# A change to a kernel

A Trainium2 kernel in raw Bass. Each change is traced through the code before it is run; then its result is given, and at the end why.

## The inputs

From the reference program:

~~~python
kernel_name = 'mk_prb_d1_jaxref_r2_9d93a5'
~~~

The reference program's inputs, by name, type and shape:

~~~text
L0_attn_x: float32 [2, 4096, 512]
L0_attn_A_ssm: float32 [512, 16]
L0_attn_B_ssm: float32 [512, 16]
L0_attn_C_ssm: float32 [512, 16]
L0_attn_D_ssm: float32 [512]
L0_attn_scale1: float32 [512]
L0_attn_scale2: float32 [512]
L0_attn_w1: float32 [512, 2048]
L0_attn_b1: float32 [2048]
L0_attn_w2: float32 [2048, 512]
L0_attn_b2: float32 [512]
L0_ffn_w_gate: float32 [1408, 512]
L0_ffn_w_up: float32 [1408, 512]
L0_ffn_w_down: float32 [512, 1408]
~~~

## The kernel

This version passes the check below. Parts that the changes do not touch are left out, as marked.

~~~python
from contextlib import ExitStack
import concourse.bass as bass
from concourse import mybir
ALU = mybir.AluOpType
ACT = mybir.ActivationFunctionType
F32 = mybir.dt.float32
F32R = mybir.dt.float32r
I32 = mybir.dt.int32
AX = mybir.AxisListType.X
P = 128
TOK = 8192
NT = TOK // P
D = 512
# ... lines 14 to 16 left out
NST = 16
# ... lines 18 to 22 left out
S0 = 112
PRE0 = 180
BIG = 4194304.0
FLOOR = 1.5 * BIG
SHRINK = 1.0 - 1.5 * 2.0 ** -22
MAGIC = float(0x5F3759DF)
C_ID, C_DT, C_J, C_MASK, C_IOTA, C_N = 0, 128, 144, 145, 149, 278
E0, LAM, TH, OM, CF, CC, A8, NL = range(8)
PASSES = ((0, 0), (0, 1), (1, 0))
HEAD = ([("w", i) for i in range(22)] + [("x", 0)] + [("w", i) for i in range(22, 27)] + [("h", 0)]
        + [("w", 27), ("w", 28), ("h", 1), ("w", 29), ("x", 1)] + [("w", i) for i in range(30, 34)])
NJ = len(HEAD)
JOBS = list(HEAD)
# ... lines 36 to 39 left out
JOF = {job: m for m, job in enumerate(JOBS)}
# ... lines 41 to 50 left out
def turns(s):
    h = h_jobs(s - 1)[0]
    x = h_jobs(s - 2)[1]
    return [m for m in (h, x) if m is not None]
TURNS = list(range(NJ)) + [m for s in range(NSTEP + 2) for m in turns(s)]
TPOS = {m: n + 1 for n, m in enumerate(TURNS)}
PLAN = [("bn", t) for t in range(16)]
for _b in range(8):
    PLAN += [("uw", t) for t in range(8 * _b, 8 * _b + 8)]
    if _b < 6:
        PLAN += [("bn", t) for t in range(8 * _b + 16, 8 * _b + 24)]
    elif _b == 6:
# ... lines 63 to 73 stand in the diff
        return 512
    return CW[(i - 22) // 4] if kind == "w" else CW[i % 3]
def build(nc, x, A, B, C, Dv, sc1, sc2, w1, b1, w2, b2, wg, wu, wd, cst, out):
    xt = x.rearrange("b (c t) d -> (b c) t d", t=P)
    ot = out.rearrange("b (c t) d -> (b c) t d", t=P)
    r_U = nc.dram_tensor("r_U", [32, P, NT, 16], F32, kind="Internal").ap()
    r_Y = nc.dram_tensor("r_Y", [16, P, P * 16], F32, kind="Internal").ap()
    r_Z = nc.dram_tensor("r_Z", [NT, P, D], F32, kind="Internal").ap()
# ... lines 82 to 88 stand in the diff
        def sem(name):
            return ctx.enter_context(nc.semaphore(name))
        def sems(name, n):
# ... lines 92 to 98 stand in the diff
        rst = sbt(ctx, "rst", [P, 8, 2, 8])
        rtmp = sbt(ctx, "rtmp", [P, 2, 16])
        a128 = sbt(ctx, "a128", [P, 2 * NV])
        actx = ExitStack()
        Wd = [sbt(actx, f"Wd{h}", [P, 11, D], F32R) for h in range(2)]
# ... lines 104 to 107 left out
        qa = sbt(actx, "qa", [P, 3, 512])
        qb = sbt(actx, "qb", [P, 2, 512])
        qs = sbt(actx, "qs", [P, 4, 2, 32])
# ... lines 111 to 115 left out
        px = sbt(pctx, "px", [P, 4, D])
        kctx = ExitStack()
        kI = sbt(kctx, "kI", [P, P + 1])
# ... lines 119 to 130 stand in the diff
        sctx = ExitStack()
        base_ssm = nc.sbuf_base
        sU = sbt(sctx, "sU", [P, NT, 16])
        sUc = sbt(sctx, "sUc", [P, 2, 2, 8, NT])
        sT = sbt(sctx, "sT", [P, 2, 2, 4, P])
        sV = sbt(sctx, "sV", [P, 2, 4, 2, NST])
# ... lines 137 to 163 left out
        yl0 = sbt(mctx, "yl0", [P, D])
        zl = sbt(mctx, "zl", [P, D])
        b2r = sbt(mctx, "b2r", [P, D])
# ... lines 167 to 170 left out
        PB, ACC = [bank[7], bank[4]], bank[0:4]
        mctx.close()
        s_mx, s_sc, s_rc, s_rw, s_pa, s_ab = sem("mx"), sem("sc"), sem("rc"), sem("rw"), sem("pa"), sem("ab")
        s_t, s_q, s_ph, s_tr, s_hi, s_lo, s_src = (
            sem("t"), sem("q"), sem("ph"), sem("tr"), sem("hi"), sem("lo"), sem("src"))
# ... lines 176 to 182 stand in the diff
            sem("whi"), sem("wlo"), sem("xn"), sem("x1"), sem("sq"), sem("r2"), sem("hs0"))
        s_hs, s_hhi, s_hlo, s_zx0, s_zx1 = sem("hs"), sem("hhi"), sem("hlo"), sem("zx0"), sem("zx1")
# ... lines 185 to 192 stand in the diff
        def slot(t):
            return 0 if t < 4 else t % 2
# ... lines 195 to 207 left out
        def job_dst(m):
            kind, i = JOBS[m]
            if kind == "w":
                return w_dst(i)
# ... lines 212 to 217 stand in the diff
        def blk(ap):
            return ap.rearrange("p (b k) -> p b k", k=16)
        def bc(ap, nb):
            return ap.unsqueeze(2).to_broadcast([P, nb, 16])
        def col(v):
            return v.rearrange("(g p) -> p g", p=P)
# ... lines 224 to 227 left out
        def sync_program(e):
            def load_w(m):
                if m >= NJ or HEAD[m][0] == "h":
                    return
                kind, i = HEAD[m]
                n = job_width(m)
                if m >= 4:
                    e.wait_ge(s_pa, m - 3)
                e.dma_start(xin[:, m % 4, 0:n], w_src(i) if kind == "w" else xt[i]).then_inc(d_xin[NLOAD[m] % 4], 16)
            def px_load(n):
                if n >= len(LOADS):
                    return
                if n >= 4:
# ... lines 241 to 262 stand in the diff
            def u_out(t):
                if t % 8 == 7:
                    b = t // 8
                    e.wait_ge(s_uw, t + 1)
                    e.dma_start(r_U[:, :, 8 * b:8 * b + 8, :].rearrange("g t c k -> t g (c k)"),
                                ub[:].rearrange("p g c k -> p g (c k)")).then_inc(d_uo, 16)
            def u_load(v):
                if v:
                    e.wait_ge(s_uc, v)
                else:
                    e.wait_ge(d_uo, 16 * 8)
                e.dma_start(sU[:], r_U[v]).then_inc(d_sU, 16)
            def first_channel(v, h):
# ... lines 276 to 284 stand in the diff
                    if v:
                        e.wait_ge(s_e, 2 * v)
                    else:
                        e.wait_ge(d_uo, 16 * 8)
                    for i in range(2):
                        e.dma_start(sV[:, h, :, i], bass.AP(r_V.tensor, NST * (first_channel(v, h) + 16 * i),
                                                            [[D * NST, P], [NST, 4], [1, NST]])).then_inc(d_sV[h], 16)
            def tw_load(v):
# ... lines 293 to 296 left out
                for h in range(2):
# ... lines 298 to 300 left out
                    for q in range(4):
                        e.dma_start(sW[32 * q:32 * q + 32, h, q % 2],
                                    bass.AP(r_W.tensor, NST * P * (first_channel(v, h) + q),
                                            [[16 * NST * P, 2], [P, NST], [1, P]])).then_inc(d_sW[h], 16)
# ... lines 305 to 320 left out
            def all_done():
                e.wait_ge(s_z, NT)
# ... lines 323 to 325 left out
                e.wait_ge(s_ph, LASTJ + 1)
                for i in range(4):
                    e.wait_ge(d_zo[i], 16 * (NT // 4))
            def vectors():
                ssm_done()
                e.dma_start(b2r[:], bass.AP(b2.tensor, 0, [[0, P], [1, D]])).then_inc(d_cv[0], 16)
# ... lines 332 to 383 left out
            def window(s):
# ... lines 385 to 399 left out
                if 0 <= k < 2 * NV:
# ... lines 401 to 403 left out
                    if k % 2:
# ... lines 405 to 407 left out
                        if v % 2:
                            e.wait_ge(s_yo, 2 * v + 2)
# ... lines 410 to 452 stand in the diff
                    vectors()
                    pre_load(0)
# ... lines 455 to 460 left out
            z_out(NT - 1)
            w_load(3)
            pre_load(5)
            for n in range(2, 16 * NB + 2):
# ... lines 465 to 472 left out
                step = f - 3 if b == 0 else f - 2
                if 0 <= step < 12:
                    prepare(4 * (b + 1) + step // 3, step % 3)
            for i in range(8):
                e.wait_ge(d_oo[i], 16 * (NT // 8))
        def tensor_program(e):
            def turn(m):
                nk = job_width(m) // P
                for k in range(nk):
                    if k == 0:
                        e.wait_ge(s_ph, m + 1)
# ... lines 484 to 487 left out
                    ins = e.matmul(TRB[:, k * P:(k + 1) * P], qa[:, m % 3, k * P:(k + 1) * P], ident,
                                   is_transpose=True, start=True, stop=True)
                    if k == nk - 1:
                        ins.then_inc(s_tr, 1)
            def gu_half(s, bi, part=range(KD)):
# ... lines 493 to 495 left out
                for k in part:
                    for p_, (xh, wh) in enumerate(PASSES):
                        if bi == 0 and k == 0 and p_ == 0:
                            e.wait_ge(s_lo, max(TPOS[JOF["x", i]], TPOS[WLAST]))
                            if s >= 2:
                                e.wait_ge(s_src, NSOURCE[JOF["h", s - 2]])
# ... lines 502 to 505 left out
            def down(s):
                i, c = s // 3, s % 3
                nk = CW[c] // P
                m = JOF["h", s]
                for k in range(nk):
                    for p_, (hh, wh) in enumerate(PASSES):
                        if k == 0 and p_ == 0:
                            e.wait_ge(s_lo, max(TPOS[m], TPOS[DLAST[c]]))
# ... lines 514 to 520 stand in the diff
                        if k == nk - 1 and p_ == 2:
                            ins.then_inc(s_dn, 1)
# ... lines 523 to 537 stand in the diff
                    for q in range(4):
                        ins = e.matmul(SSB[0][32 * q:32 * q + 32, P * h:P * h + P],
# ... lines 540 to 583 left out
            def h_turn(t):
# ... lines 585 to 591 left out
                elif t < 6:
                    e.wait_ge(s_z, NT)
# ... lines 594 to 596 left out
                for k in range(KD):
                    ins = e.matmul(T[:, k * P:(k + 1) * P], X[:, k * P:(k + 1) * P], ident,
                                   is_transpose=True, start=True, stop=True)
# ... lines 600 to 616 left out
            def mlp2(n):
# ... lines 618 to 621 left out
                if n == 0:
                    e.wait_ge(s_src, NSOURCE[JOF["h", NSTEP - 1]])
                for j in range(4):
                    if f == 0 and b:
                        e.wait_ge(s_o, 4 * (b - 1) + j + 1)
                    for p_, (gh, wh) in enumerate(PASSES):
# ... lines 628 to 631 left out
                    elif f == 15:
                        ins.then_inc(s_acc, 1)
            for m in range(NJ + 2):
                if m >= 2:
                    turn(m - 2)
                for p in range(3 * m - 75, 3 * m - 72):
                    if 0 <= p < 24:
# ... lines 639 to 645 stand in the diff
            for s in range(NSTEP + 1):
                window(s)
# ... lines 648 to 652 left out
            for n in range(2, 16 * NB + 2):
# ... lines 654 to 657 left out
                step = f - 3 if b == 0 else f - 2
# ... lines 659 to 661 left out
        def vector_program(e):
            n_rs = [0, 0]
            def rsqrt(which, s_step, v, y, t, s_end=None):
                def after():
                    e.wait_ge(s_step, n_rs[which])
                def done(ins):
                    ins.then_inc(s_step, 1)
                    n_rs[which] += 1
                def guess():
                    after()
                    done(e.tensor_scalar(y.bitcast(I32), v.bitcast(I32), -0.5, MAGIC, ALU.mult, ALU.add))
                def square():
                    after()
                    done(e.tensor_tensor(t, y, y, ALU.mult))
                def residue():
                    after()
                    done(e.scalar_tensor_tensor(t, t, -0.5, v, ALU.mult, ALU.mult))
                def better():
                    after()
                    done(e.scalar_tensor_tensor(y, t, 1.5, y, ALU.add, ALU.mult))
                def best():
                    after()
                    ins = e.scalar_tensor_tensor(y, t, 1.5, y, ALU.add, ALU.mult)
                    if s_end is None:
                        done(ins)
                    else:
                        ins.then_inc(s_end, 1)
                return [guess, square, residue, better, square, residue, better, square, residue, best]
            def h_mult(s):
                m, n = JOF["h", s], CW[s % 3]
                e.wait_ge(s_sg, s + 1)
                e.wait_ge(s_gu, s + 1)
                e.wait_ge(s_pa, m - 1)
                e.tensor_tensor(src[:, m % 2, 0:n], UB_[s % 2][:, 0:n], sg[:, 0:n], ALU.mult).then_inc(s_src, 1)
# ... lines 696 to 736 stand in the diff
                tin = TRB[:, 0:nk * P].rearrange("p (k c) -> p k c", c=P)
                e.wait_ge(s_hi, TPOS[m])
                e.tensor_tensor(lo, tin, hi.bitcast(F32), ALU.subtract).then_inc(s_lo, 1)
            def stats(t):
                n = LOADAT["bn", t]
                e.wait_ge(d_px[n % 4], 16 * (n // 4 + 1))
                if t >= 2:
                    e.wait_ge(s_ba, t - 1)
# ... lines 745 to 778 stand in the diff
                        px[:, n % 4].rearrange("p (s i j k) -> p i s j k", i=2, j=2, k=8)[:, i],
                        mv[:, t, 0:1], rst[:, b, 1, j:j + 1], ALU.subtract, ALU.mult)
                ins.then_inc(s_uw, 1)
            def kernel_heads():
                e.wait_ge(s_ka, 1)
                e.wait_ge(d_cs, 16)
                e.tensor_tensor(ks[:, LAM], ks[:, E0], cs[:, C_DT:C_DT + NST].unsqueeze(1).to_broadcast([P, 4, NST]),
                                ALU.mult).then_inc(s_kd, 1)
                e.wait_ge(s_kd, 1)
                e.tensor_scalar(ks[:, NL], ks[:, LAM], -1.0, None, ALU.mult).then_inc(s_kd, 1)
                e.wait_ge(s_ka, 2)
                e.tensor_scalar(ks[:, OM], ks[:, TH], 1.0, None, ALU.add).then_inc(s_kd, 1)
                e.wait_ge(s_kd, 3)
                e.tensor_tensor(ks[:, OM], ks[:, OM], ks[:, E0], ALU.mult).then_inc(s_kd, 1)
                e.wait_ge(s_kd, 4)
                e.reciprocal(ks[:, OM], ks[:, OM]).then_inc(s_kd, 1)
                e.wait_ge(s_kd, 5)
                e.scalar_tensor_tensor(ks[:, OM], ks[:, TH], 2.0, ks[:, OM], ALU.mult, ALU.mult).then_inc(s_kd, 1)
                e.wait_ge(s_kd, 6)
                e.wait_ge(d_kin[1], 16)
                e.tensor_tensor(ks[:, CF], ks[:, OM], kA[:, 1], ALU.mult).then_inc(s_kd, 1)
                e.wait_ge(s_kd, 7)
                e.wait_ge(d_kin[4], 16)
                e.tensor_tensor(ks[:, CF], ks[:, CF], kv[:, 1].unsqueeze(2).to_broadcast([P, 4, NST]), ALU.mult
                                ).then_inc(s_kd, 1)
                e.wait_ge(s_kd, 8)
                e.wait_ge(d_kin[2], 16)
                e.tensor_tensor(ks[:, CC], ks[:, CF], kA[:, 2], ALU.mult).then_inc(s_kd, 1)
                e.wait_ge(d_kin[3], 16)
                e.tensor_tensor(kv[:, 0], kv[:, 0], kv[:, 1], ALU.mult).then_inc(s_kd, 1)
                e.memset(kR[:], 0.0).then_inc(s_kd, 1)
            def ssm_scan(v, h):
# ... lines 811 to 814 left out
                else:
                    e.wait_ge(d_a128, 16 * 32)
                    e.wait_ge(d_uo, 16 * 8)
# ... lines 818 to 825 left out
            todo = []
            def window(s):
# ... lines 828 to 856 left out
                if x_ is not None:
                    x_norm(x_, (i + 1) % 4, lambda: e.wait_ge(d_xs[(i + 1) % 4], 16 * ((i + 1) // 4 + 1)))
                    front(x_)
                for n in plan_slice(s):
                    if not LATER[n]:
                        continue
                    kind, t = LATER[n]
                    if kind == "bn":
# ... lines 865 to 876 stand in the diff
                    hi, lo = Wp[f][0][:, r], Wp[f][1][:, r]
                    e.wait_ge(s_whi, n + 1)
                    e.tensor_tensor(lo, wst[:, n % 2], hi.bitcast(F32), ALU.subtract).then_inc(s_wlo, 1)
            def tile_add(t):
                X, Y = xl[slot(t)][:], yl[slot(t)][:]
                e.wait_ge(d_xl[t % 2], 16 * (t // 2 + 1))
                e.tensor_scalar(X, X, mv[:, t, 0:1], rst[:, t // 8, 0, t % 8:t % 8 + 1], ALU.subtract, ALU.mult
# ... lines 884 to 887 left out
            def tile_root(t):
# ... lines 889 to 891 left out
                e.tensor_scalar(vv, ss, 1.0 / D, 1e-6, ALU.mult, ALU.add).then_inc(s_r2, 1)
# ... lines 893 to 897 left out
                e.tensor_scalar(X, X, yy, None, ALU.mult).then_inc(s_hs0, 1)
            def tile_low(t):
# ... lines 900 to 903 left out
                for k in range(KD):
                    ins = e.scalar_tensor_tensor(
# ... lines 906 to 911 left out
            def gelu_parts(n):
# ... lines 913 to 917 left out
                e.tensor_tensor(G2[1][:, n % 2], gf[:, n % 2], G2[0][:, n % 2].bitcast(F32), ALU.subtract
                                ).then_inc(s_glo, 1)
            def result(b):
                for j in range(4):
                    t = 4 * b + j
                    if j == 3:
                        e.wait_ge(s_w2, 16 * b + 16)
                    else:
# ... lines 926 to 932 stand in the diff
                    if kind == "x":
# ... lines 934 to 955 stand in the diff
                    prepare((s - PRE0) // 3, (s - PRE0) % 3)
            w_low(0)
# ... lines 958 to 962 left out
            z_add(NT - 1)
            w_low(3)
            for n in range(2, 16 * NB + 2):
# ... lines 966 to 972 left out
                step = f - 3 if b == 0 else f - 2
                if 0 <= step < 12:
                    prepare(4 * (b + 1) + step // 3, step % 3)
        def scalar_program(e):
# ... lines 977 to 985 stand in the diff
                hi, _ = job_dst(m)
                tin = TRB[:, 0:nk * P].rearrange("p (k c) -> p k c", c=P)
                e.wait_ge(s_tr, TPOS[m])
                if kind == "x" and i >= 2:
                    e.wait_ge(s_gu, 3 * (i - 2) + 3)
                if kind == "h" and i >= 2:
                    e.wait_ge(s_dn, i - 1)
                e.activation(hi, tin, ACT.Copy).then_inc(s_hi, 1)
            def silu(s):
                n = CW[s % 3]
                e.wait_ge(s_g, s + 1)
                if s >= 1:
                    e.wait_ge(s_src, NSOURCE[JOF["h", s - 1]])
                e.activation(sg[:, 0:n], GB[s % 2][:, 0:n], ACT.Silu).then_inc(s_sg, 1)
            def kernel_heads():
                e.wait_ge(d_kin[0], 16)
                e.activation(ks[:, E0], kA[:, 0], ACT.Exp).then_inc(s_ka, 1)
                e.wait_ge(s_kd, 1)
                e.activation(ks[:, TH], ks[:, LAM], ACT.Tanh, scale=0.5).then_inc(s_ka, 1)
                e.activation(ks[:, A8], ks[:, LAM], ACT.Exp, scale=-128.0).then_inc(s_ka, 1)
            def kernel_taps(j):
                g, n = j // NST, j % NST
# ... lines 1008 to 1024 stand in the diff
                if g:
# ... lines 1026 to 1038 stand in the diff
                    e.wait_ge(s_y, v - 1)
                e.activation(sUc[:, v % 2].rearrange("p i c k -> p k (i c)"), sU[:], ACT.Copy).then_inc(s_uc, 1)
            def ssm_result(v):
# ... lines 1042 to 1045 left out
                for r in range(2):
                    e.activation(to[:, v % 2, r], SSB[r][:].rearrange("p (h b t) -> p h b t", h=2, b=2)[:, :, :, ::-1],
                                 ACT.Copy).then_inc(s_yo, 1)
            def window(s):
                k = s - S0
# ... lines 1051 to 1069 left out
            def w_high(f):
                for r in range(2):
                    n = 2 * f + r
                    e.wait_ge(d_wl[n % 2], 16 * (n // 2 + 1))
                    e.activation(Wp[f][0][:, r], wst[:, n % 2], ACT.Copy).then_inc(s_whi, 1)
# ... lines 1075 to 1080 left out
            def tile_high(t):
# ... lines 1082 to 1089 left out
                if t == 4:
                    e.wait_ge(s_ph, LASTJ + 1)
                    e.wait_ge(s_z, NT)
                    for i in range(4):
                        e.wait_ge(d_zo[i], 16 * (NT // 4))
                for k in range(KD):
                    ins = e.activation(H[:, k, j * P:(j + 1) * P], T[:, k * P:(k + 1) * P], ACT.Copy,
                                       scale=vec[:, 16 + k:17 + k])
                ins.then_inc(s_hhi, 1)
            def prepare(t, part):
                if t < NT and part == 0:
                    tile_square(t)
                if t < NT and part == 2:
                    tile_high(t)
            def gelu(n):
                f = n % 16
                e.wait_ge(s_w1, n + 1)
                if n == 0:
                    e.wait_ge(d_cv[2], 16)
# ... lines 1109 to 1114 stand in the diff
                if 1 <= m <= NJ:
# ... lines 1116 to 1135 stand in the diff
                    prepare((s - PRE0) // 3, (s - PRE0) % 3)
            w_high(0)
# ... lines 1138 to 1143 left out
            for n in range(2, 16 * NB + 2):
# ... lines 1145 to 1149 left out
                step = f - 3 if b == 0 else f - 2
                if 0 <= step < 12:
                    prepare(4 * (b + 1) + step // 3, step % 3)
        def gpsimd_program(e):
# ... lines 1154 to 1163 stand in the diff
                                ALU.mult).then_inc(s_pa, 1)
            def dequant(m):
                n = job_width(m)
# ... lines 1167 to 1188 stand in the diff
                if v:
                    e.wait_ge(s_y, v)
                else:
                    e.wait_ge(s_sz, 2)
                e.tensor_tensor(sB[:, h, :, 1:32], sS[:, :, 0:31],
                                cs[:, C_MASK:C_MASK + 4].unsqueeze(2).to_broadcast([P, 4, 31]), ALU.mult
                                ).then_inc(s_sb, 1)
            def window(s):
                k = s - S0
# ... lines 1198 to 1208 left out
                if k == -2:
                    e.wait_ge(d_uo, 16 * 8)
# ... lines 1211 to 1214 left out
            def tile_z(t):
# ... lines 1216 to 1222 left out
                elif t == 4:
                    e.wait_ge(s_lo, LASTJ + 1)
                    e.wait_ge(s_z, NT)
                    for i in range(4):
                        e.wait_ge(d_zo[i], 16 * (NT // 4))
# ... lines 1228 to 1231 left out
            def prepare(t, part):
                if t < NT and part == 0:
                    tile_z(t)
            for m in range(NJ + 2):
                if m < NJ:
# ... lines 1237 to 1249 stand in the diff
                if PRE0 <= s <= NSTEP and (s - PRE0) // 3 < 4:
                    prepare((s - PRE0) // 3, (s - PRE0) % 3)
            for n in range(2, 16 * NB + 2):
                b, f = n // 16, n % 16
                step = f - 3 if b == 0 else f - 2
                if 0 <= step < 12:
                    prepare(4 * (b + 1) + step // 3, step % 3)
# ... lines 1257 to 1302 left out
~~~

## The check

Each version is built for the chip and then run in the instruction-level simulator with its race detector on. The run must end, and the outputs must be finite and agree with the reference within bounds. A version can fail by a data race, a semaphore race, a deadlock, NaN or inf, wrong values, a read of memory that it has not written, or a refusal by the build. The simulator fills memory that was never written with NaN and refuses most reads of bytes that still belong to an earlier tile. The race detector takes semaphore waits and drains, with what follows from them, as order. Queue order serves between TensorE's matmuls and transposes, except in the row-tile case below; on another engine it does not order a compute instruction's write after an earlier compute instruction's read, whatever the distance. It also counts as data races, when nothing orders them, two engines on one PSUM bank and 32-partition quadrant, reads included; two matmuls from different row tiles of one tiling mode into one bank and quadrant; and two Pool instructions in which different Q7 cores both read or both write the same 16 partitions, the cores being counted from each operand's start partition. A wait on an engine's compute instruction covers its earlier compute instructions. Most reads of SBUF or PSUM bytes last written under another tensor's name are refused, padding included.

## Change 1, to the kernel above

~~~diff
--- before.py
+++ after.py
@@ -63,11 +63,15 @@
         PLAN += [None] * 6
 LOADS = [p for p in PLAN if p]
 LOADAT = {p: n for n, p in enumerate(LOADS)}
-LATER = PLAN[8:]
+LATER = PLAN[4:]
+ROOTS = [(0, 4), (4, 8)] + [(t, t + 8) for t in range(8, NT, 8)]
+def rooted(t):
+    return [lo <= t < hi for lo, hi in ROOTS].index(True) + 1
 def plan_slice(s):
     def upto(s):
-        return min(len(LATER), (len(LATER) * (s + 1) + S0 - 4) // (S0 - 3))
+        return min(len(LATER), max(0, min(s - 1, 4)) + max(0, (len(LATER) - 4) * (s - 4) // (S0 - 9)))
     return range(upto(s - 1) if s else 0, max(upto(s), upto(s - 1) if s else 0))
+MSSM = JOF["h", S0 - 4]
 def job_width(m):
     kind, i = JOBS[m]
     if kind == "x" or (kind == "w" and i < 22):
@@ -82,7 +86,7 @@
     r_K = nc.dram_tensor("r_K", [D, 256], F32, kind="Internal").ap()
     r_W = nc.dram_tensor("r_W", [D, NST * P], F32, kind="Internal").ap()
     r_V = nc.dram_tensor("r_V", [P, D * NST], F32, kind="Internal").ap()
-    r_s = nc.dram_tensor("r_s", [3, D * NST], F32, kind="Internal").ap()
+    r_s = nc.dram_tensor("r_s", [D * NST], F32, kind="Internal").ap()
     with ExitStack() as ctx:
         def sbt(c, name, shape, dt=F32):
             return c.enter_context(nc.sbuf_tensor(name, shape, dt))
@@ -92,7 +96,7 @@
             return [sem(f"{name}{i}") for i in range(n)]
         bank = [ctx.enter_context(nc.psum_tensor(f"bank{i}", [P, 512], F32)) for i in range(8)]
         GB, UB_, TRB, DNB, SSB = [bank[0], bank[2]], [bank[1], bank[3]], bank[5], bank[6], [bank[4], bank[7]]
-        KB = [bank[6], bank[7]]
+        KB, VB, BB = bank[7], bank[6], bank[4]
         cs = sbt(ctx, "cs", [P, C_IOTA])
         ident = cs[:, C_ID:C_ID + P]
         mv = sbt(ctx, "mv", [P, NT, 2])
@@ -119,12 +123,10 @@
         kA = sbt(kctx, "kA", [P, 3, 4, NST])
         kv = sbt(kctx, "kv", [P, 2, 4])
         ks = sbt(kctx, "ks", [P, 8, 4, NST])
-        kE = sbt(kctx, "kE", [P, 4, P + 1])
+        kE = sbt(kctx, "kE", [P, 8, P + 1])
         kC = sbt(kctx, "kC", [P, 4, P])
-        kW = sbt(kctx, "kW", [P, NST, P])
         kR = sbt(kctx, "kR", [P, 256])
-        kvb = sbt(kctx, "kvb", [P, 4, 256])
-        kve = sbt(kctx, "kve", [P, 4, 256])
+        kV = sbt(kctx, "kV", [P, P, NST])
         kctx.close()
         ub = sbt(pctx, "ub", [P, 32, 8, 16])
         pctx.close()
@@ -176,7 +178,7 @@
         s_g, s_gu, s_sg, s_dn, s_z = sem("g"), sem("gu"), sem("sg"), sem("dn"), sem("z")
         s_bn, s_ba, s_rs, s_rb, s_uw = sem("bn"), sem("ba"), sem("rs"), sem("rb"), sem("uw")
         s_kd, s_ka, s_kE, s_kC, s_kK = sem("kd"), sem("ka"), sem("kE"), sem("kC"), sem("kK")
-        s_kRa, s_kR, s_kWn, s_kVe, s_kVm = sem("kRa"), sem("kR"), sem("kWn"), sem("kVe"), sem("kVm")
+        s_kRa, s_kR, s_kT, s_kV = sem("kRa"), sem("kR"), sem("kT"), sem("kV")
         s_uc, s_e, s_scan, s_sb, s_y, s_yo, s_sz = (
             sem("uc"), sem("e"), sem("scan"), sem("sb"), sem("y"), sem("yo"), sem("sz"))
         s_whi, s_wlo, s_xn, s_x1, s_sq, s_r2, s_hs0 = (
@@ -185,8 +187,8 @@
         s_w1, s_gl, s_ghi, s_glo, s_w2, s_acc, s_o = (
             sem("w1"), sem("gl"), sem("ghi"), sem("glo"), sem("w2"), sem("acc"), sem("o"))
         d_cs, d_kin, d_xin, d_px = sem("d_cs"), sems("d_kin", 6), sems("d_xin", 4), sems("d_px", 4)
-        d_rs, d_a128, d_rW, d_rK = sems("d_rs", 3), sem("d_a128"), sems("d_rW", 2), sem("d_rK")
-        d_vb, d_ve, d_rV, d_uo = sems("d_vb", 4), sems("d_ve", 4), sems("d_rV", 4), sem("d_uo")
+        d_rs, d_a128, d_rW, d_rK = sem("d_rs"), sem("d_a128"), sems("d_rW", 2), sem("d_rK")
+        d_rV, d_uo = sem("d_rV"), sem("d_uo")
         d_sU, d_sV, d_sW, d_sT, d_sYo = sem("d_sU"), sems("d_sV", 2), sems("d_sW", 2), sems("d_sT", 2), sem("d_sYo")
         d_xs, d_zo, d_cv, d_wl = sems("d_xs", 4), sems("d_zo", 4), sems("d_cv", 3), sems("d_wl", 2)
         d_xl, d_yl, d_zl, d_oo = sems("d_xl", 2), sems("d_yl", 2), sem("d_zl"), sems("d_oo", 8)
@@ -212,6 +214,9 @@
             if kind == "x":
                 return [h[:, i % 2] for h in XT]
             return [h[:, i % 2, 0:CW[i % 3] // P, :] for h in HT]
+        def magnitudes(m):
+            n = job_width(m)
+            return BB[:, 0:n] if m < MSSM else qb[:, m % 2, 0:n]
         def job_src(m):
             n = job_width(m)
             return xin[:, m % 4, 0:n] if JOBS[m][0] == "w" else src[:, m % 2, 0:n]
@@ -241,22 +246,15 @@
                     kind, t = LOADS[n - 4]
                     e.wait_ge(s_bn if kind == "bn" else s_uw, t + 1)
                 e.dma_start(px[:, n % 4], xt[LOADS[n][1]]).then_inc(d_px[n % 4], 16)
-            def kernel_v_load(h):
-                for n, (dst, free, done) in enumerate(((kvb, s_kVm, d_vb), (kve, None, d_ve))):
-                    e.wait_ge(d_rs[n], 16)
-                    if h >= 4 and n == 0:
-                        e.wait_ge(free, h - 3)
-                    if h >= 4 and n == 1:
-                        e.wait_ge(d_rV[h % 4], 16 * (h // 4))
-                    e.dma_start(dst[:, h % 4], bass.AP(r_s.tensor, n * D * NST + h * 256, [[0, P], [1, 256]])
-                                ).then_inc(done[h % 4], 16)
-            def kernel_w_out(j):
-                if j % 8 == 7:
-                    g, n = j // NST, j % NST
-                    i, o = j // 8, n - 7
-                    e.wait_ge(s_kWn, (j + 1) // 2)
-                    e.dma_start(r_W[g * P:(g + 1) * P, o * P:(o + 8) * P],
-                                kW[:, o:o + 8].rearrange("p n k -> p (n k)")).then_inc(d_rW[i % 2], 16)
+            def kernel_w_out(i):
+                g, n = i // 4, 4 * (i % 4)
+                e.wait_ge(s_kE, 4 * i + 4)
+                e.dma_start(r_W[g * P:(g + 1) * P, n * P:(n + 4) * P].rearrange("p (n k) -> p n k", k=P),
+                            kE[:, 4 * (i % 2):4 * (i % 2) + 4, 0:P]).then_inc(d_rW[i % 2], 16)
+            def kernel_v_out(g):
+                e.wait_ge(s_kV, 4 * g + 4)
+                e.dma_start(r_V[:, g * P * NST:(g + 1) * P * NST], kV[:].rearrange("p d n -> p (d n)")
+                            ).then_inc(d_rV, 16)
             def kernel_row(g):
                 e.wait_ge(s_kR, g + 1)
                 e.dma_start(r_K[g * P:(g + 1) * P], kR[:]).then_inc(d_rK, 16)
@@ -276,9 +274,9 @@
                 return 32 * (v // 2) + 8 * (v % 2) + 4 * h
             def decay_load(n):
                 q, i, h = n // 8, n // 4 % 2, n % 4
-                e.wait_ge(d_rs[2], 16)
+                e.wait_ge(d_rs, 16)
                 e.dma_start(a128[32 * q + 16 * i:32 * q + 16 * i + 16, h::4],
-                            bass.AP(r_s.tensor, 2 * D * NST + NST * (4 * h + q + 16 * i), [[1, NST], [32 * NST, 16]]),
+                            bass.AP(r_s.tensor, NST * (4 * h + q + 16 * i), [[1, NST], [32 * NST, 16]]),
                             allow_slow_non_contiguous=True).then_inc(d_a128, 16)
             def v_load(v):
                 for h in range(2):
@@ -410,43 +408,36 @@
                             e.dma_start(r_Y[v // 2], sY[:].rearrange("p t k -> p (t k)")).then_inc(d_sYo, 16)
                 if s >= 3 and s % 3 == 2 and i + 3 < NT:
                     x_load(i + 3)
+            e.dma_start(kA[:, 0], A.rearrange("(g p) n -> p g n", p=P)).then_inc(d_kin[0], 16)
             e.dma_start(cs[:], cst[:, 0:C_IOTA]).then_inc(d_cs, 16)
-            for n, par in enumerate((A, B, C)):
+            load_w(0)
+            for n, par in ((1, B), (2, C)):
                 e.dma_start(kA[:, n], par.rearrange("(g p) n -> p g n", p=P)).then_inc(d_kin[n], 16)
+            e.dma_start(kv[:, 1], col(sc1), allow_slow_non_contiguous=True).then_inc(d_kin[4], 16)
             e.dma_start(kv[:, 0], col(Dv), allow_slow_non_contiguous=True).then_inc(d_kin[3], 16)
-            e.dma_start(kv[:, 1], col(sc1), allow_slow_non_contiguous=True).then_inc(d_kin[4], 16)
+            load_w(1)
+            for n in range(2):
+                px_load(n)
+            load_w(2)
+            for n in range(2, 4):
+                px_load(n)
             e.dma_start(kI[:], cst[:, C_IOTA:C_N]).then_inc(d_kin[5], 16)
-            for m in range(3):
-                load_w(m)
-            for n in range(3):
-                px_load(n)
             for m in range(NJ + 2):
-                if 3 <= m < 11:
-                    px_load(LOADAT["bn", m - 3] + 3)
-                j = 2 * m - 4
-                if 0 <= j < 64:
-                    if j % 16 == 2 and j > 2:
-                        kernel_row(j // 16 - 1)
-                    kernel_w_out(j)
-                if 4 <= m < 33:
-                    kernel_v_load(m - 1)
-                if 4 <= m < 36:
-                    h = m - 4
-                    e.wait_ge(s_kVm, h + 1)
-                    e.dma_start(r_V[:, h * 256:(h + 1) * 256], kve[:, h % 4]).then_inc(d_rV[h % 4], 16)
-                if 0 <= j < 64:
-                    kernel_w_out(j + 1)
+                load_w(m + 3)
+                j = 2 * m - 2
+                if 2 <= j < 66 and j % 4 == 2:
+                    kernel_w_out(j // 4)
+                if 16 < j < 66 and j % 16 == 2:
+                    kernel_row(j // 16 - 1)
+                    kernel_v_out(j // 16 - 1)
                 if m == 1:
-                    for n, (i, done, v) in enumerate(((NL, s_kd, 2), (CF, s_kd, 8), (A8, s_ka, 3))):
-                        e.wait_ge(done, v)
-                        e.dma_start(r_s[n].rearrange("(g p n) -> p g n", p=P, n=NST), ks[:, i]).then_inc(d_rs[n], 16)
-                    for h in range(3):
-                        kernel_v_load(h)
-                load_w(m + 3)
+                    e.wait_ge(s_ka, 3)
+                    e.dma_start(r_s.rearrange("(g p n) -> p g n", p=P, n=NST), ks[:, A8]).then_inc(d_rs, 16)
                 if m == NJ - 1:
                     for i in range(4):
                         x_load(i)
             kernel_row(3)
+            kernel_v_out(3)
             for s in range(NSTEP + 1):
                 window(s)
                 if s == PRE0 - 1:
@@ -514,7 +505,7 @@
                             if c == 0 and i:
                                 e.wait_ge(s_z, i)
                             if s == 0:
-                                e.wait_ge(s_kR, 3)
+                                e.wait_ge(s_kV, 16)
                         ins = e.matmul(DNB[:], HT[hh][:, s % 2, k, :], Wd[wh][:, 4 * c + k, :],
                                        start=(c == 0 and k == 0 and p_ == 0),
                                        stop=(c == 2 and k == nk - 1 and p_ == 2))
@@ -523,15 +514,19 @@
             def kernel_sum(j):
                 g, n = j // NST, j % NST
                 e.wait_ge(s_kC, j + 1)
-                if g >= 2 and n == 0:
-                    e.wait_ge(s_kR, g - 1)
-                e.matmul(KB[g % 2][:, 0:P], ident, kC[:, j % 4], start=(n == 0), stop=(n == NST - 1)
-                         ).then_inc(s_kK, 1)
+                if n == 0 and g:
+                    e.wait_ge(s_kR, g)
+                e.matmul(KB[:, 0:P], ident, kC[:, j % 4], start=(n == 0), stop=(n == NST - 1)).then_inc(s_kK, 1)
+                if j % 4 == 0 and j:
+                    e.wait_ge(s_kV, j // 4)
+                e.matmul(VB[:, j % 4 * P:(j % 4 + 1) * P], kC[:, j % 4], ident, is_transpose=True, start=True, stop=True
+                         ).then_inc(s_kT, 1)
             def ssm_states(v):
                 e.wait_ge(s_uc, v + 1)
                 if v:
                     e.wait_ge(s_yo, 2 * v)
                 else:
+                    e.wait_ge(s_q, MSSM)
                     e.wait_ge(s_kR, 4)
                 for h in range(2):
                     e.wait_ge(d_sV[h], 32 * (v + 1))
@@ -639,7 +634,7 @@
                         gu_half(p // 8, p // 4 % 2, range(p % 4, p % 4 + 1))
                 if m in (33, 36):
                     down((m - 33) // 3)
-                j = 2 * m - 4
+                j = 2 * m - 2
                 if 0 <= j < 64:
                     kernel_sum(j)
                     kernel_sum(j + 1)
@@ -696,41 +691,41 @@
             def x_norm(m, slot_, wait):
                 i = JOBS[m][1]
                 wait()
-                e.wait_ge(s_rb, i // 8 + 1)
+                e.wait_ge(s_rb, rooted(i))
                 e.wait_ge(s_pa, m - 1)
                 e.tensor_scalar(src[:, m % 2], xin[:, slot_], mv[:, i, 0:1], rst[:, i // 8, 0, i % 8:i % 8 + 1],
                                 ALU.subtract, ALU.mult).then_inc(s_src, 1)
-            def front(m, between=None):
-                kind, i = JOBS[m]
+            def biggest(m):
                 n = job_width(m)
-                nb = n // 16
-                s_, r_ = qs[:, m % 4, 0, 0:nb], qs[:, m % 4, 1, 0:nb]
-                if kind == "w":
+                s_ = qs[:, m % 4, 0, 0:n // 16]
+                if JOBS[m][0] == "w":
                     e.wait_ge(d_xin[NLOAD[m] % 4], 16 * (NLOAD[m] // 4 + 1))
                 else:
                     e.wait_ge(s_src, NSOURCE[m])
                 if m >= 4:
                     e.wait_ge(s_ph, m - 3)
                 e.tensor_reduce(s_, blk(job_src(m)), AX, ALU.max, apply_absolute_value=True).then_inc(s_mx, 1)
-                if between is not None:
-                    mid_a(between)
+            def inverse(m):
+                nb = job_width(m) // 16
+                e.wait_ge(s_sc, m + 1)
+                e.reciprocal(qs[:, m % 4, 1, 0:nb], qs[:, m % 4, 0, 0:nb]).then_inc(s_rc, 1)
+            def front(m):
+                s_ = qs[:, m % 4, 0, 0:job_width(m) // 16]
+                biggest(m)
                 e.wait_ge(s_mx, m + 1)
                 e.tensor_scalar(s_, s_, 1.0 / 6.0, 1e-12, ALU.mult, ALU.max).then_inc(s_sc, 1)
-                e.wait_ge(s_sc, m + 1)
-                e.reciprocal(r_, s_).then_inc(s_rc, 1)
-                if kind == "w":
-                    e.wait_ge(s_rc, m + 1)
-                    e.tensor_scalar(r_, r_, SHRINK, None, ALU.mult).then_inc(s_rw, 1)
+                inverse(m)
             def mid_a(m):
-                n = job_width(m)
-                Aa, Bb = qa[:, m % 3, 0:n], qb[:, m % 2, 0:n]
+                Aa, Bb = qa[:, m % 3, 0:job_width(m)], magnitudes(m)
                 e.wait_ge(s_ab, m + 1)
                 e.scalar_tensor_tensor(Aa, Bb, FLOOR, Aa, ALU.max, ALU.add).then_inc(s_t, 1)
             def mid_b(m):
                 n = job_width(m)
-                Aa, Bb = qa[:, m % 3, 0:n], qb[:, m % 2, 0:n]
+                Aa, Bb = qa[:, m % 3, 0:n], magnitudes(m)
                 e.wait_ge(s_t, m + 1)
-                e.scalar_tensor_tensor(Bb, Bb, FLOOR, Aa, ALU.max, ALU.subtract).then_inc(s_q, 1)
+                if 2 <= m < MSSM:
+                    e.wait_ge(s_ph, m - 1)
+                e.scalar_tensor_tensor(qb[:, m % 2, 0:n], Bb, FLOOR, Aa, ALU.max, ALU.subtract).then_inc(s_q, 1)
             def low(m):
                 nk = job_width(m) // P
                 hi, lo = job_dst(m)
@@ -745,34 +740,35 @@
                 e.bn_stats(st6[:, t % 2], px[:, n % 4]).then_inc(s_bn, 1)
                 e.wait_ge(s_bn, t + 1)
                 e.bn_aggr(mv[:, t], st6[:, t % 2]).then_inc(s_ba, 1)
-            def batch_rsqrt(b):
-                v = rtmp[:, 0].rearrange("p (a c) -> p a c", a=2)
-                t = rtmp[:, 1].rearrange("p (a c) -> p a c", a=2)
-                var = mv[:, 8 * b:8 * b + 8, 1]
+            def batch_rsqrt(r):
+                lo, hi = ROOTS[r]
+                b, w = lo // 8, hi - lo
+                v = rtmp[:, 0].rearrange("p (a c) -> p a c", a=2)[:, :, 0:w]
+                t = rtmp[:, 1].rearrange("p (a c) -> p a c", a=2)[:, :, 0:w]
+                var = mv[:, lo:hi, 1]
                 def var_eps():
-                    e.wait_ge(s_ba, 8 * b + 8)
-                    if b:
-                        e.wait_ge(s_rb, b)
+                    e.wait_ge(s_ba, hi)
+                    if r:
+                        e.wait_ge(s_rb, r)
                     e.tensor_scalar(v[:, 0], var, 1e-5, None, ALU.add).then_inc(s_rs, 1)
                     n_rs[0] += 1
                 def both_eps():
                     e.wait_ge(s_rs, n_rs[0])
                     e.scalar_tensor_tensor(v[:, 1], v[:, 0], 1e-6, var, ALU.mult, ALU.add).then_inc(s_rs, 1)
                     n_rs[0] += 1
-                return [var_eps, both_eps, *rsqrt(0, s_rs, v, rst[:, b], t, s_rb)]
+                return [var_eps, both_eps, *rsqrt(0, s_rs, v, rst[:, b, :, lo % 8:lo % 8 + w], t, s_rb)]
             def uwrite(t):
                 b, j = t // 8, t % 8
                 n = LOADAT["uw", t]
                 e.wait_ge(d_px[n % 4], 16 * (n // 4 + 1))
-                e.wait_ge(s_rb, b + 1)
+                e.wait_ge(s_rb, rooted(t))
                 if j == 0 and b:
                     e.wait_ge(d_uo, 16 * b)
                 elif j == 0:
                     e.wait_ge(d_rK, 16 * 4)
-                    e.wait_ge(d_rW[0], 16 * 4)
-                    e.wait_ge(d_rW[1], 16 * 4)
-                    for i in range(4):
-                        e.wait_ge(d_rV[i], 16 * 8)
+                    e.wait_ge(d_rW[0], 16 * 8)
+                    e.wait_ge(d_rW[1], 16 * 8)
+                    e.wait_ge(d_rV, 16 * 4)
                 for i in range(2):
                     ins = e.tensor_scalar(
                         ub[:, :, j, 8 * i:8 * i + 8].rearrange("p (s j) k -> p s j k", j=2),
@@ -865,12 +861,11 @@
                         stats(t)
                     else:
                         uwrite(t)
-                    if kind == "bn" and t % 8 == 7:
-                        todo.extend(batch_rsqrt(t // 8))
-                    if kind == "uw" or t == 15:
-                        for step in todo[0:2]:
-                            step()
-                        del todo[0:2]
+                    if kind == "bn" and t + 1 == ROOTS[rooted(t) - 1][1]:
+                        todo.extend(batch_rsqrt(rooted(t) - 1))
+                for step in todo[0:3]:
+                    step()
+                del todo[0:3]
             def w_low(f):
                 for r in range(2):
                     n = 2 * f + r
@@ -926,7 +921,7 @@
                         e.wait_ge(s_acc, 3 * b + j + 1)
                     e.wait_ge(s_zx1, t + 1)
                     e.tensor_tensor(zx[b % 2][:, j], ACC[j][:], zx[b % 2][:, j], ALU.add).then_inc(s_o, 1)
-            head_steps = []
+            kernel_heads()
             for m in range(NJ + 2):
                 if m < NJ:
                     kind, i = HEAD[m]
@@ -934,22 +929,20 @@
                         x_norm(m, m % 4, lambda: e.wait_ge(d_xin[NLOAD[m] % 4], 16 * (NLOAD[m] // 4 + 1)))
                     elif kind == "h":
                         h_mult(i)
-                    front(m, m - 1 if m else None)
-                elif m == NJ:
+                    biggest(m)
+                if m == 1:
+                    for t in range(4):
+                        stats(t)
+                    for step in batch_rsqrt(0):
+                        step()
+                if 1 <= m <= NJ:
                     mid_a(m - 1)
+                if m < NJ:
+                    inverse(m)
                 if 1 <= m <= NJ:
                     mid_b(m - 1)
-                if 3 <= m < 11:
-                    stats(m - 3)
-                if m == 11:
-                    head_steps = batch_rsqrt(0)
-                if 11 <= m < 22:
-                    for step in head_steps[m - 11:m - 10] if m < 21 else head_steps[10:]:
-                        step()
                 if m >= 2:
                     low(m - 2)
-                if m == 1:
-                    kernel_heads()
             for s in range(NSTEP + 1):
                 window(s)
                 if s >= PRE0 and (s - PRE0) // 3 < 4:
@@ -977,9 +970,11 @@
             def magnitude(m):
                 n = job_width(m)
                 e.wait_ge(s_pa, m + 1)
-                if m >= 2:
+                if 1 <= m < MSSM:
+                    e.wait_ge(s_q, m)
+                elif m >= MSSM:
                     e.wait_ge(s_ph, m - 1)
-                e.activation(qb[:, m % 2, 0:n], qa[:, m % 3, 0:n], ACT.Abs, scale=BIG).then_inc(s_ab, 1)
+                e.activation(magnitudes(m), qa[:, m % 3, 0:n], ACT.Abs, scale=BIG).then_inc(s_ab, 1)
             def high(m):
                 kind, i = JOBS[m]
                 nk = job_width(m) // P
@@ -1008,17 +1003,18 @@
                 if j == 0:
                     e.wait_ge(s_kd, 2)
                     e.wait_ge(d_kin[5], 16)
-                if j >= 4:
-                    e.wait_ge(s_kC, j - 3)
-                    e.wait_ge(s_kWn, ((j - 4) | 1) // 2 + 1)
-                e.activation(kE[:, j % 4], kI[:], ACT.Exp, scale=ks[:, NL, g, n:n + 1]
+                if j >= 8:
+                    e.wait_ge(s_kC, j - 7)
+                    i = j // 4 - 2
+                    e.wait_ge(d_rW[i % 2], 16 * (i // 2 + 1))
+                e.activation(kE[:, j % 8], kI[:], ACT.Exp, scale=ks[:, NL, g, n:n + 1]
                              ).then_inc(s_kE, 1)
                 e.wait_ge(s_kE, j + 1)
                 if j == 0:
                     e.wait_ge(s_kd, 9)
                 if j >= 4:
-                    e.wait_ge(s_kK, j - 3)
-                e.activation(kC[:, j % 4], kE[:, j % 4, 1:P + 1], ACT.Copy, scale=ks[:, CC, g, n:n + 1]
+                    e.wait_ge(s_kT, j - 3)
+                e.activation(kC[:, j % 4], kE[:, j % 8, 1:P + 1], ACT.Copy, scale=ks[:, CC, g, n:n + 1]
                              ).then_inc(s_kC, 1)
             def kernel_row(g):
                 e.wait_ge(s_kK, g * NST + 16)
@@ -1026,13 +1022,17 @@
                     e.wait_ge(d_rK, 16 * g)
                 else:
                     e.wait_ge(s_kd, 11)
-                e.activation(kR[:, 0:P - 1], KB[g % 2][:, 0:P - 1], ACT.Copy).then_inc(s_kRa, 1)
+                e.activation(kR[:, 0:P - 1], KB[:, 0:P - 1], ACT.Copy).then_inc(s_kRa, 1)
                 e.wait_ge(s_kRa, g + 1)
-                e.activation(kR[:, P - 1:P], KB[g % 2][:, P - 1:P], ACT.Identity, bias=kv[:, 0, g:g + 1]
+                e.activation(kR[:, P - 1:P], KB[:, P - 1:P], ACT.Identity, bias=kv[:, 0, g:g + 1]
                              ).then_inc(s_kR, 1)
-            def kernel_v(h):
-                e.wait_ge(d_vb[h % 4], 16 * (h // 4 + 1))
-                e.activation(kvb[:, h % 4], kvb[:, h % 4], ACT.Exp, scale=cs[:, C_J:C_J + 1]).then_inc(s_kVe, 1)
+            def kernel_v(i):
+                g, n = i // 4, 4 * (i % 4)
+                e.wait_ge(s_kT, 4 * i + 4)
+                if g and n == 0:
+                    e.wait_ge(d_rV, 16 * g)
+                e.activation(kV[:].rearrange("p d n -> p n d")[:, n:n + 4], VB[:].rearrange("p (n d) -> p n d", d=P),
+                             ACT.Copy).then_inc(s_kV, 1)
             def ssm_inputs(v):
                 e.wait_ge(d_sU, 16 * (v + 1))
                 if v >= 2:
@@ -1109,6 +1109,7 @@
                 if n >= 2:
                     e.wait_ge(s_glo, n - 1)
                 e.activation(gf[:, n % 2], PB[n % 2][:], ACT.Gelu, bias=vec[:, f:f + 1]).then_inc(s_gl, 1)
+            kernel_heads()
             for m in range(NJ + 2):
                 if m < NJ and HEAD[m][0] == "h" and HEAD[m][1]:
                     silu(HEAD[m][1])
@@ -1116,20 +1117,17 @@
                     magnitude(m - 1)
                 if m == 26:
                     silu(0)
-                j = 2 * m - 4
+                j = 2 * m - 2
+                if 0 < j <= 64 and j % 16 == 0:
+                    kernel_row(j // 16 - 1)
                 if 0 <= j < 64:
-                    if j % 16 == 2 and j > 2:
-                        kernel_row(j // 16 - 1)
                     kernel_taps(j)
-                if 4 <= m < 36:
-                    kernel_v(m - 4)
                 if m >= 2:
                     high(m - 2)
                 if 0 <= j < 64:
                     kernel_taps(j + 1)
-                if m == 1:
-                    kernel_heads()
-            kernel_row(3)
+                if 0 < j <= 64 and j % 4 == 0:
+                    kernel_v(j // 4 - 1)
             for s in range(NSTEP + 1):
                 window(s)
                 if s >= PRE0 and (s - PRE0) // 3 < 4:
@@ -1154,10 +1152,14 @@
             def scaled(m):
                 kind, i = JOBS[m]
                 n = job_width(m)
+                if m < NJ:
+                    s_, r_ = qs[:, m % 4, 0, 0:n // 16], qs[:, m % 4, 1, 0:n // 16]
+                    e.wait_ge(s_mx, m + 1)
+                    e.tensor_scalar(s_, s_, 1.0 / 6.0, 1e-12, ALU.mult, ALU.max).then_inc(s_sc, 1)
+                e.wait_ge(s_rc, m + 1)
                 if kind == "w":
+                    e.tensor_scalar(r_, r_, SHRINK, None, ALU.mult).then_inc(s_rw, 1)
                     e.wait_ge(s_rw, NWEIGHT[m])
-                else:
-                    e.wait_ge(s_rc, m + 1)
                 if m >= 3:
                     e.wait_ge(s_tr, max(TPOS[m - 3], TPOS[m - 3]))
                 e.tensor_tensor(blk(qa[:, m % 3, 0:n]), blk(job_src(m)), bc(qs[:, m % 4, 1, 0:n // 16], n // 16),
@@ -1167,22 +1169,6 @@
                 e.wait_ge(s_q, m + 1)
                 e.tensor_tensor(blk(qa[:, m % 3, 0:n]), blk(qb[:, m % 2, 0:n]), bc(qs[:, m % 4, 0, 0:n // 16], n // 16),
                                 ALU.mult).then_inc(s_ph, 1)
-            def kernel_w(j):
-                if j % 2:
-                    g, n = j // NST, j % NST
-                    e.wait_ge(s_kE, j + 1)
-                    if j == 1:
-                        e.wait_ge(d_kin[2], 16)
-                    if j >= 16:
-                        i = j // 8 - 2
-                        e.wait_ge(d_rW[i % 2], 16 * (i // 2 + 1))
-                    e.tensor_tensor(kW[:, n - 1:n + 1], kE[:, j % 4 - 1:j % 4 + 1, 0:P],
-                                    kA[:, 2, g, n - 1:n + 1].unsqueeze(2).to_broadcast([P, 2, P]), ALU.mult
-                                    ).then_inc(s_kWn, 1)
-            def kernel_v(h):
-                e.wait_ge(s_kVe, h + 1)
-                e.wait_ge(d_ve[h % 4], 16 * (h // 4 + 1))
-                e.tensor_tensor(kve[:, h % 4], kve[:, h % 4], kvb[:, h % 4], ALU.mult).then_inc(s_kVm, 1)
             def ssm_mask(v, h):
                 w = 2 * v + h
                 e.wait_ge(s_scan, w + 1)
@@ -1237,13 +1223,6 @@
                     scaled(m)
                 if 1 <= m <= NJ:
                     dequant(m - 1)
-                j = 2 * m - 4
-                if 0 <= j < 64:
-                    kernel_w(j)
-                if 4 <= m < 36:
-                    kernel_v(m - 4)
-                if 0 <= j < 64:
-                    kernel_w(j + 1)
             for s in range(NSTEP + 2):
                 if s <= NSTEP:
                     window(s)
~~~

### Trace

1. The hunks, in order.
   - Plan: `LATER = PLAN[4:]` (was 8), new `ROOTS`/`rooted`, new `plan_slice`, `MSSM`.
   - `r_s` keeps one row. `KB` is bank 7, `VB` bank 6, `BB` bank 4.
   - SBUF: `kE` has 8 slots, `kV` is added; `kW`, `kvb`, `kve` go. Semaphores: `s_kT`, `s_kV` in; `d_rs` and `d_rV` become single.
   - `magnitudes(m)` selects `BB` or `qb`.
   - Sync: new `kernel_w_out` and `kernel_v_out`; preamble reordered; head loop without its `px_load`.
   - Tensor: `kernel_sum` adds transposes into `VB`; `down` waits on `s_kV`; `ssm_states` waits on `s_q`.
   - Vector: `front` is split, statistics of tiles 0-3 run at m = 1, roots follow `ROOTS`, the window pops three steps.
   - Scalar: `magnitude`, taps, `kernel_row`, `kernel_v` change; `kernel_heads` moves first.
   - GpSimd: scale and shrink move into `scaled`; `kernel_w` and `kernel_v` go.

2. Space and legality. `kW` (8192 bytes per partition) is replaced by `kV` (128·16·4 = 8192). `kE` grows by 4·129·4 = 2064, while `kvb` and `kve` release 8192, so the total shrinks. ACT writes fp32 to bank 4, which is legal. `mid_a` and `mid_b` each take one PSUM tensor input, within VectorE's limit of one. GpSimd touches only `qs`, `qa`, `qb`, `src` and `xin` in its changed lines.

3. Bank 4 as `BB`. Is `magnitude(m)` able to overwrite what `mid_b(m-1)` still reads? It waits `s_q, m`, which is the completion of `mid_b(m-1)`. `mid_a(m)` waits `s_ab, m + 1`. The `qb` write in `mid_b` waits `s_ph, m - 1`, so `dequant(m-2)` has read the slot. At the handover, `ssm_states(0)` waits `s_q, MSSM`, which covers every job below `MSSM`.

4. `s_sc` now has two writers: GpSimd for m < NJ and VectorE's `front` for later jobs. Can increments swap? VectorE's `inverse(NJ-1)` waits `s_sc` ≥ NJ before any `front` runs, so the writers are ordered. For `qs`, `biggest(m)` waits `s_ph, m - 3`, that is `dequant(m-4)` finished. `scaled` waits `s_mx` before writing `s_` and `s_rc` before scaling `r_`, and waits `s_rw` before reading `r_`.

5. Taps and `kE`. Tap j = 8 reuses slot 0: it waits `s_kC` ≥ 1 and `d_rW[0]` ≥ 16, the output of taps 0-3. Sync issues that at m = 2 after `s_kE` ≥ 4; scalar produces tap 3 at m = 2 and tap 8 at m = 5. At j = 62 sync issues group 15, giving 8 outputs per semaphore, equal to `uwrite`'s `16 * 8`.

6. `VB`. Transposes 0-3 raise `s_kT` to 4; `kernel_v(0)` runs in scalar's m = 3. Transpose 4 waits `s_kV` ≥ 1. Is that a cycle? Scalar's tap 5 needs only `s_kT` ≥ 2, and `high(1)` needs turn 1, issued earlier in tensor's m = 3. No cycle. The last, `kernel_v(15)`, is at m = 33 after `high(31)`; tensor issues `turn(31)` before `down(0)` waits `s_kV, 16`. `kernel_v(4)` at m = 11 waits `d_rV` 16, issued by sync at m = 10. `KB`: tap 16's matmul waits `s_kR` ≥ 1, after `kernel_row(0)`.

7. Values. The factor C leaves W and enters V through `CC = CF·C`; C depends on channel and state only, so the product is kept if the omitted constants agree (`C_J` against the tap offsets is not printed). The `kV` layout (channel, state) matches the r_V column order `g * P * NST + d * NST + n`.

8. Roots. `batch_rsqrt(0)` waits `s_ba` ≥ 4, after four `stats` calls on `px` slots 0-3, all loaded in the preamble. That much is met. `x_norm` for x0 and x1 waits `s_rb` ≥ 1.

9. `px` loads by number. Before the change, sync issues loads 0-2 in the preamble, then `px_load(LOADAT["bn", m - 3] + 3)` for m = 3..10, which is 3..10. So 0..10 are issued before the windows, and the window begins at load 11 while `LATER[0]` was `("bn", 8)`, load 8: three ahead. After the change the preamble issues 0-3, and the removed head loop leaves nothing else. `LATER[0]` is now `("bn", 4)`, load 4. Who issues loads 4, 5 and 6?

10. The sync window's loading line is omitted (lines 385 to 399 among others), but the hunk offsets run −276/+274 to −410/+408, so nothing in between altered. The passing version fixes its effect: the first plan item of the window makes load item + 3, and each load must be issued once for `d_px` counts to hold. With `LATER[0]` at 4, that gives 7 first. For it to give 4 it would need an offset of 0 where the old plan needed 3. `px_load` itself keeps no counter: it uses its argument and the wait on `LOADS[n - 4]`.

11. Following the failure: load 7 waits `s_bn` ≥ 4, met by the head statistics, and fills slot 3. The next, load 8, waits for item 4: `s_bn` ≥ 5. VectorE's `stats(4)` waits `d_px[0]`, 16·(4//4 + 1) = 32; load 0 gave 16. Only load 4 or load 8 can raise it, load 4 is never issued, and load 8 waits on `stats(4)`. VectorE stops at its window s = 2 (`upto(2)` = 1) and sync stops in its own window. Everything behind them starves.

12. Remaining places. `uwrite` waits no `d_rs` before `ub` covers `ks`; `decay_load` waits it on sync, and its position in the window is omitted. The todo list drains three steps a window: root 1 is queued when bn 7 runs at s = 5 and is done by s = 8, apparently before x4 is normalised around s = 9; the hidden indices prevent more.

13. Weighing. The head appears sound, with bank 4 and bank 6 reuse closed by `s_q` and `s_kV`. The missing loads 4-6 would stop the run in the first windows on every schedule. The remaining doubt is the omitted loading line. The forecast is a deadlock between sync's `px_load(8)` and VectorE's `stats(4)`.

Verdict before the run: it deadlocks (chance of passing: 17 in 100).

### Result

The version deadlocked.

~~~text
DeadlockException: Deadlock detected!
simulate(): machine quiescent with 30 timeline(s) still parked — deadlock:
  core 0 I-192: parked on SemWait { wait: SyncWait { sync_type: semaphore, id: 118, ant_name: Some("bn"), wait_mode: sem_ge_imm, wait_value: Some(5), wait_reg: None }, receive_overhead_ns: 0 }
  core 0 I-20532: parked on SemWait { wait: SyncWait { sync_type: semaphore, id: 169, ant_name: Some("d_px0"), wait_mode: sem_ge_imm, wait_value: Some(32), wait_reg: None }, receive_overhead_ns: 11 }
  core 0 I-2763: parked on SemWait { wait: SyncWait { sync_type: semaphore, id: 112, ant_name: Some("src"), wait_mode: sem_ge_imm, wait_value: Some(5), wait_reg: None }, receive_overhead_ns: 29 }
  core 0 I-30703: parked on SemWait { wait: SyncWait { sync_type: semaphore, id: 112, ant_name: Some("src"), wait_mode: sem_ge_imm, wait_value: Some(5), wait_reg: None }, receive_overhead_ns: 8 }
~~~

## Trying a fix

Steps 9 to 11 found this. The wait on `bn` for 5 is sync's `px_load(8)`; the wait on `d_px0` for 32 is VectorE's `stats(4)`. A repair must issue loads 4, 5 and 6 once, in order, before sync's windows; the head loop can.

~~~diff
--- before.py
+++ after.py
@@ -425,4 +425,6 @@
             for m in range(NJ + 2):
                 load_w(m + 3)
+                if 3 <= m < 6:
+                    px_load(m + 1)
                 j = 2 * m - 2
                 if 2 <= j < 66 and j % 4 == 2:
~~~

Loads 4 to 6 wait for `s_bn` 1 to 3, raised by the head statistics, which need only preamble loads, so no cycle arises. With load 4, `d_px[0]` reaches 32 and `stats(4)` runs; load 7 likely follows from the window. The risk is a second fault behind the deadlock, in the SSM handover or the `ub` overlay, or a different offset in the left-out loading line. Passing looks the more probable outcome. Chance of passing: 77 in 100.

The patched version passed the check.

The run confirms that loads 4 to 6 were missing and, by passing, supports the guess that the window starts at load 7; the patched version was not run on a chip. The fault is cured; of the change, only the removal of the head loop's loading is partly taken back. "in order, before sync's windows" is too strict: these loads use different slots and wait only for head statistics, so issuing all three in any order before sync's wait in `px_load(8)` would serve.

## Why change 1 failed

The rule is the code's own wait arithmetic: the wait for 32 on `d_px[0]` ends only after two loads into slot 0, and `px_load` issues just the number it is given. With load 4 missing, the next load into that slot is load 8, which itself waits for `stats(4)`. Before the change the head loop's `px_load` line bridged preamble and window. A chip would hang as well: an unsatisfiable set of semaphore waits is a cause of kernel hangs that the Trainium skill's page on debugging hangs names.

The trace in hindsight. Steps 9 to 11 decided it and hold. Step 10 inferred the three-ahead load in the window, whose line is left out, from the hunk offsets and the old plan's numbers; the deadlock message and the pass with just loads 4 to 6 added support it. Step 12's two open points, that root 1 is "apparently" done before x4 and the `d_rs` doubt, concern lines that the patched version keeps; that version passed the check.

To carry over. When a change moves the point where a prefetched list passes from one loop to another, list every load number that each remaining issuer covers, prefetch distance included, and look for a gap or a repeat before comparing the consumer's waits.
